# A change to a kernel

A Trainium2 kernel in Tile for eight cores. Each change is traced through the code before it is run; then its result is given, and at the end why.

## The inputs

From the reference program:

~~~python
kernel_name = 'mk_conv_attn_hybrid_d2_conv_nchw256_52d0c3'
~~~

The reference program's inputs, by name, type and shape, before any split over the cores:

~~~text
x: bfloat16 [1, 256, 48, 48]
L0_conv_Wq: bfloat16 [256, 256]
L0_conv_bq: bfloat16 [256]
L0_conv_Wk: bfloat16 [256, 256]
L0_conv_bk: bfloat16 [256]
L0_conv_Wv: bfloat16 [256, 256]
L0_conv_bv: bfloat16 [256]
L0_conv_Wo: bfloat16 [256, 256]
L0_conv_bo: bfloat16 [256]
L1_attn_W0: bfloat16 [256, 256]
L1_attn_b0: bfloat16 [256]
L1_attn_Ws: bfloat16 [256, 64]
L1_attn_bs: bfloat16 [64]
L1_attn_Wqkv: bfloat16 [256, 768]
L1_attn_bqkv: bfloat16 [768]
L1_attn_Wout: bfloat16 [256, 256]
L1_attn_bout: bfloat16 [256]
L1_ffn_Wg: bfloat16 [256, 8]
L1_ffn_bg: bfloat16 [8]
L1_ffn_W1: bfloat16 [8, 256, 1024]
L1_ffn_b1: bfloat16 [8, 1024]
L1_ffn_W2: bfloat16 [8, 1024, 256]
L1_ffn_b2: bfloat16 [8, 256]
~~~

## The kernel

This version passes the check below. Parts that the changes do not touch are left out, as marked.

~~~python
# ... lines 1 to 3 stand in the diff
from concourse.masks import make_identity
ACT = mybir.ActivationFunctionType
ALU = mybir.AluOpType
AX = mybir.AxisListType
F32 = mybir.dt.float32
BF = mybir.dt.bfloat16
I32 = mybir.dt.int32
U32 = mybir.dt.uint32
PSUM = bass.MemoryType.PSUM
GROUPS = [list(range(8))]
NPX = 2304
CAP = 128
LIMIT = 2.0 * (8.0 * 60.0) ** 2 / 1.05
T = 288
NQ = 1152
TT = 96
QT = 9
NSLOT = 81
SH = 256
XCH = ((0, 448, 288), (448, 704, 448), (1152, 704, 448), (1856, 448, 288))
def input_shard_spec():
    return {}
def kernel(tc, ins, outs):
    nc = tc.nc
    X = ins["x"].rearrange("a c h w -> (a c) (h w)")
# ... lines 29 to 32 left out
    with tc.tile_pool(name="const", bufs=1) as cp, tc.tile_pool(name="work", bufs=1) as wk, tc.tile_pool(name="psT", bufs=1, space=PSUM) as pt:
        def pj(shape, dt=F32):
            return pt.tile(shape, dt, name="pj", tag="pj")
        dum = wk.tile([1, 2], F32, name="dum")
        nc.vector.memset(dum[:], 0.0)
        nc.scalar.activation(dum[:, 1:2], dum[:, 0:1], ACT.Exp)
        rows_e = cp.tile([6, 128], BF, name="rows_e")
        nc.scalar.dma_start(out=rows_e[0:2, :], in_=w["L0_conv_bk"].rearrange("(a n) -> a n", n=128))
        nc.scalar.dma_start(out=rows_e[2:6, :].rearrange("p (d n) -> p d n", d=2), in_=w["L0_conv_bq"].rearrange("(a b n) -> a b n", b=1, n=64).broadcast_to([4, 2, 64]))
        bvb = cp.tile([128, 256], BF, name="bvb")
        nc.scalar.dma_start(out=bvb[:], in_=vec("L0_conv_bv").broadcast_to([128, 256]))
        nhalf = cp.tile([128, 3, 1], F32, name="nhalf")
        nc.vector.memset(nhalf[:], -0.5)
        xs = cp.tile([128, 2, NPX], BF, name="xs")
        for off, n, a in XCH:
            nc.sync.dma_start(out=xs[:, :, off:off + n], in_=X[:, off:off + n].rearrange("(k p) n -> p k n", p=128))
        wz = cp.tile([128, 512], BF, name="wz")
        nc.vector.memset(wz[:], 0.0)
        idb = cp.tile([128, 128], BF, name="idb")
        make_identity(nc, idb[:])
        gm = cp.tile([128, 16, 8], F32, name="gm")
        nc.gpsimd.memset(gm[:], 0.125)
        nc.gpsimd.affine_select(out=gm[:], in_=gm[:], compare_op=ALU.is_ge, fill=0.0, base=0, pattern=[[-8, 16], [0, 8]], channel_multiplier=1)
        nc.gpsimd.affine_select(out=gm[:], in_=gm[:], compare_op=ALU.is_ge, fill=0.0, base=7, pattern=[[8, 16], [0, 8]], channel_multiplier=-1)
# ... lines 57 to 59 left out
            return t
        wk_n = load2("L0_conv_Wk", 256, nc.gpsimd)
        wq_n = load2("L0_conv_Wq", 256, nc.gpsimd)
        wv_n = load2("L0_conv_Wv", 256, nc.gpsimd)
        n_act = sum(c[2] for c in XCH)
# ... lines 65 to 75 stand in the diff
        nc.gpsimd.memset(one_r[:], 1.0)
        kvo = cp.tile([128, 2, 516], BF, name="kvo")
        kva = cp.tile([128, 18, 516], BF, name="kva")
        kvs, kvg = kva[:, 0:2], [kva[:, 2:10], kva[:, 10:18]]
        def vview(t, i):
            return t[:, i, 256:516].rearrange("p (h d) -> p h d", h=4)
        for t in (kvo, kvs):
            for i in range(2):
                nc.gpsimd.memset(vview(t, i)[:, :, 64:65], 1.0)
        wo_n = load2("L0_conv_Wo", 256, nc.sync)
# ... lines 86 to 102 left out
        nc.sync.dma_start(out=bgb[:], in_=vec("L1_ffn_bg").broadcast_to([TT, 8]))
        b2n = cp.tile([8, 256], BF, name="b2n")
        nc.sync.dma_start(out=b2n[:], in_=w["L1_ffn_b2"])
        w1 = cp.tile([128, 8, 2, 1024], BF, name="w1")
        w2 = cp.tile([128, 8, 8, 256], BF, name="w2")
        junk = wk.tile([128, 512], BF, name="junk")
        stc = wk.tile([128, 4], F32, name="stc")
        aacc = [wk.tile([128, 2], F32, name="aacc%d" % c) for c in range(len(XCH) - 1)] + [stc[:, 2:4]]
        nblk = sum((n + 511) // 512 for _, n, _ in XCH)
# ... lines 112 to 133 stand in the diff
        w0T = cp.tile([128, 2, 256], BF, name="w0T")
        cole = cp.tile([128, 6], F32, name="cole")
        cols = cp.tile([128, 64], F32, name="cols")
        b0c = cp.tile([128, 2], BF, name="b0c")
        wsr = cp.tile([128, 2, 64], BF, name="wsr")
# ... lines 139 to 145 left out
        mask4 = cp.tile([128, 4, 64], BF, name="mask4")
        osb = wk.tile([128, QT, 64], BF, name="osb")
        sel0 = cp.tile([8, 128], BF, name="sel0")
        iot = cp.tile([TT, 3, 8], F32, name="iot")
        cap = cp.tile([TT, CAP], BF, name="cap")
# ... lines 151 to 156 stand in the diff
            def warm(n, ps, rhs):
                for _ in range(n):
                    nc.tensor.matmul(ps[:, 0, 0:rhs.shape[-1]], wz[:, 0:128], rhs, start=True, stop=True)
            def transpose_w(dst, src, eng, ps):
                for co in range(2):
# ... lines 162 to 192 stand in the diff
            def evac_k(dst, ps, co, eng):
                out, in_ = dst[:, :, co * 128:(co + 1) * 128], ps.rearrange("p (a n) -> p a n", a=2)
                if eng is nc.scalar:
# ... lines 196 to 239 stand in the diff
                for c in range(4):
                    u, j = divmod(4 * n + c, QT)
                    if runs and runs[-1][1] == u:
                        runs[-1][3] += 1
                    else:
                        runs.append([c, u, j, 1])
                for c, u, j, m in runs:
                    i, co = divmod(u, 2)
                    for r in range(2):
# ... lines 249 to 254 stand in the diff
                    for c in range(4):
                        u, j = divmod(4 * n + c, QT)
                        i, co = divmod(u, 2)
                        v0 = 256 + (2 * co + r) * 65
                        if j >= 7:
                            held.append((p, r, c, u, j, i, v0))
                            continue
                        for g in range(2):
                            h = slice(g * 64, g * 64 + 64)
                            nc.tensor.matmul(o[:, g, j * 65:j * 65 + 65], p[h, r, c * 128:(c + 1) * 128], key_tile(i)[h, v0:v0 + 65], start=(u == 0 and r == 0 and j == 0), stop=(u == 35 and r == 1), skip_group_check=True)
                if len(held) >= 8 or n == NSLOT - 1:
                    for p, r, c, u, j, i, v0 in held:
                        nc.tensor.matmul(o[:, 2, (j - 7) * 65:(j - 6) * 65], p[:, r, c * 128:(c + 1) * 128], key_tile(i)[:, v0:v0 + 65], start=(u == 0 and r == 0 and j == 7), stop=(u == 35 and r == 1), skip_group_check=True)
                    held.clear()
            work = {}
# ... lines 270 to 276 stand in the diff
                        nc.tensor.transpose(ps[:, m, co * 128:(co + 1) * 128], wop[:, co, m * 128:(m + 1) * 128], idb[:])
                nc.vector.tensor_copy(woT[:], ps[:])
            ksq = xs[:].rearrange("p k n -> p (k n)").rearrange("p (i n) -> p i n", n=256)
            qsq = wk.tile([128, NQ], BF, name="qsq")
            halves = cp.tile([128, 2], BF, name="halves")
# ... lines 282 to 284 left out
            def squares():
# ... lines 286 to 288 left out
                nc.gpsimd.tensor_tensor(qsq[:], qdf, qdf, ALU.mult)
                nc.gpsimd.tensor_tensor(ksq[:, 0:2], kvs[:, :, 0:256], kvs[:, :, 0:256], ALU.mult)
                for a in range(2):
                    nc.gpsimd.tensor_tensor(ksq[:, 2 + 8 * a:10 + 8 * a], kvg[a][:, :, 0:256], kvg[a][:, :, 0:256], ALU.mult)
            def norms(part):
                if part == 0:
                    nps.append(pj([128, 128]))
                    for t in range(QT):
                        nc.tensor.matmul(nps[0][:, 72 + t:73 + t], qsq[:, t * 128:(t + 1) * 128], ones[:, 0:1], start=True, stop=True)
                for i in range(6 * part, 6 * part + 6):
                    for co in range(2):
                        nc.tensor.matmul(nps[0][:, 4 * i + 2 * co:4 * i + 2 * co + 2], ksq[:, i, co * 128:(co + 1) * 128], halves[:], start=True, stop=True)
                if part == 2:
                    nc.vector.tensor_reduce(nrm[:, 0:1], nps[0][:, 0:72], AX.X, ALU.max)
                    nc.vector.tensor_reduce(nrm[:, 1:2], nps[0][:, 72:81], AX.X, ALU.max)
            def bound():
                ps = pj([1, 2, 128])
# ... lines 306 to 308 left out
                nc.vector.tensor_reduce(m2[:], ps[:], AX.X, ALU.max)
                pr = wk.tile([1, 1], F32, name="pr")
                nc.vector.tensor_tensor(pr[:], m2[:, 0, :], m2[:, 1, :], ALU.mult)
                nc.vector.tensor_single_scalar(flag[:], pr[:], LIMIT, ALU.is_le)
            def fold_s():
                ps = pj([128, 2, 64])
# ... lines 315 to 318 left out
            def center(dst, src, n):
                ps = pj([128, 1, n])
                for k in range(2):
                    nc.tensor.matmul(ps[:, 0, :], ones[:], src[:, k, :], start=k == 0, stop=k == 1)
                nc.vector.scalar_tensor_tensor(dst[:], ps[:].broadcast_to([128, 2, n]), -1.0 / 256, src[:], ALU.mult, ALU.add)
            def fold_bs():
                ps = pj([1, 64])
                for k in range(2):
                    nc.tensor.matmul(ps[:], b0c[:, k:k + 1], ws_n[:, k, :], start=k == 0, stop=k == 1)
                nc.vector.tensor_tensor(bws[:], ps[:], bs_r[:], ALU.add)
                ps = pj([TT, 64])
                nc.tensor.matmul(ps[:], ones[0:1, 0:TT], bws[:], start=True, stop=True)
                nc.vector.tensor_copy(bwsb[:], ps[:])
            def fold_qkv(c, m):
                ps = pj([128, 384])
# ... lines 334 to 336 left out
            def fold_bq(m):
                ps = pj([1, 384])
                for k in range(2):
                    nc.tensor.matmul(ps[:], b0c[:, k:k + 1], wqkv_n[:, k, m * 384:(m + 1) * 384], start=k == 0, stop=k == 1)
                nc.vector.tensor_tensor(bq2r[:, m * 384:(m + 1) * 384], ps[:], bqkv_r[:, m * 384:(m + 1) * 384], ALU.add)
            def late_cols():
                ps = pj([128, 66], BF)
                nc.tensor.transpose(ps[:], rows[:], idb[:66, :66])
                nc.vector.tensor_copy(cols[:], ps[:, 0:64])
                nc.vector.tensor_copy(b0c[:], ps[:, 64:66])
            def late_const():
# ... lines 348 to 362 left out
                nc.gpsimd.iota(cap_i[:], pattern=[[1, CAP]], base=1, channel_multiplier=0)
                nc.gpsimd.tensor_copy(cap[:], cap_i[:])
                nc.gpsimd.memset(ut[:], 1.0)
                nc.gpsimd.affine_select(out=ut[:], in_=ut[:], compare_op=ALU.is_gt, fill=0.0, base=0, pattern=[[1, TT]], channel_multiplier=-1)
                for i in range(3):
# ... lines 368 to 396 stand in the diff
                            h = slice(r * 64, r * 64 + 64)
                            nc.tensor.matmul(s[:, r, 0:256], qdf[h, j * 128:(j + 1) * 128], kc[h, 0, 0:256], start=True, stop=True)
                        nc.vector.tensor_reduce(mt[:, j, :], s[:, :, 0:256], AX.XY, ALU.max)
                    nc.vector.tensor_tensor(mx[:], mx[:], mt[:], ALU.max)
                nm = wk.tile([128, 2, 64], BF, name="nm")
                nc.vector.memset(nm[:], 0.0)
                for r in range(2):
                    nc.vector.tensor_scalar_mul(nm[:, r, 0:QT], mx[:, :, 0], -1.0)
                ps = pj([128, 128], BF)
                nc.tensor.transpose(ps[:], nm[:].rearrange("p a b -> p (a b)"), idb[:])
                nmt = wk.tile([128, 1, 128], BF, name="nmt")
                nc.vector.tensor_copy(nmt[:, 0, :], ps[:])
                pick = wk.tile([128, QT, 128], BF, name="pick")
                nc.gpsimd.memset(pick[:], 0.0)
                for r in range(2):
                    nc.gpsimd.affine_select(out=pick[:], in_=pick[:], compare_op=ALU.not_equal, fill=1.0, base=-64 * r, pattern=[[-1, QT], [0, 128]], channel_multiplier=1)
# ... lines 413 to 460 stand in the diff
                return slice(i * TT, (i + 1) * TT)
            def add_t(i, lhsT, rhs, stop=False):
                nc.tensor.matmul(ti(i), lhsT, rhs, start=False, stop=stop, skip_group_check=True)
            def add_c(c, lhsT, rhs, start=False):
                nc.tensor.matmul(accs[c][:, 0:T], lhsT, rhs, start=start, stop=False, skip_group_check=True)
            def stats(st, mv, r):
                def eps_pow(i):
                    nc.gpsimd.tensor_scalar_add(r[:, i, :], mv[:, i, 1:2], 1e-5)
                    nc.gpsimd.tensor_tensor(r[:, i, :], r[:, i, :], nhalf[0:TT, i, :], ALU.pow)
                nc.vector.bn_stats(st[:, 0, :], ti(0))
                nc.vector.bn_stats(st[:, 1, :], ti(1))
                nc.vector.bn_aggr(mv[:, 0, :], st[:, 0, :])
                eps_pow(0)
                nc.vector.bn_stats(st[:, 2, :], ti(2))
                nc.vector.bn_aggr(mv[:, 1, :], st[:, 1, :])
                eps_pow(1)
                nc.vector.bn_aggr(mv[:, 2, :], st[:, 2, :])
                eps_pow(2)
            def turn(dst, src, eng, i, pool):
                ps = pool([128, 2, TT], BF)
                for k in range(2):
# ... lines 482 to 490 stand in the diff
                    add_t(i, ones[0:1, 0:TT], bo_r[:])
# ... lines 492 to 497 stand in the diff
                    for t in range(3):
                        for a in range(2):
                            nc.tensor.matmul(ps[a * 64:(a + 1) * 64, t].rearrange("p m n -> p (m n)"), osb[:, 3 * i + t, :], idb[:, a * 64:(a + 1) * 64], start=True, stop=True)
                    (vcopy, scopy, vcopy)[i](oT[:, :, 3 * i:3 * i + 3, :].rearrange("p m t n -> p t m n"), ps[:])
                warm2(2)
# ... lines 503 to 513 left out
                tT = wk.tile([128, 2, T], BF, name="tT")
# ... lines 515 to 521 left out
                for c in range(2):
                    scopy(tT[:, c, :], accs[c][:, 0:T])
                warm2(6)
                ps = ph([TT, 3, 64])
# ... lines 526 to 528 left out
                for i in range(3):
                    nc.scalar.activation(x1[:, i, :], ti(i), ACT.Identity, bias=mv1[:, i, 0:1], scale=-1.0)
                for i in range(3):
                    nc.vector.scalar_tensor_tensor(sl[:, i, :], ps[:, i, :], r1[:, i, :], bwsb[:], ALU.mult, ALU.add)
                    nc.vector.tensor_reduce(mx[:, i, :], sl[:, i, :], AX.X, ALU.max, negate=True)
                    nc.scalar.activation(se[:, i, :], sl[:, i, :], ACT.Exp, bias=mx[:, i, :], accum_out=sm[:, i, :])
# ... lines 535 to 538 left out
                warm2(8)
                zp = pm([128, 3, 64])
                for i in range(3):
                    nc.vector.reciprocal(sm[:, i, :], sm[:, i, :])
                    nc.vector.scalar_tensor_tensor(smr[:, i, :], sm[:, i, :], -1.0, r1[:, i, :], ALU.mult, ALU.mult)
                    nc.vector.tensor_scalar(sw[:, i, :], se[:, i, :], sm[:, i, :], None, ALU.mult)
                    nc.vector.tensor_scalar(swr[:, i, :], se[:, i, :], smr[:, i, :], None, ALU.mult)
                    for c in (2, 0, 1):
                        lhsT = ones[0:TT, :] if c == 2 else x1[:, i, c * 128:(c + 1) * 128]
                        nc.tensor.matmul(zp[:, c, :], lhsT, (sw if c == 2 else swr)[:, i, :], start=i == 0 and c == 2, stop=i == 2 and c == 1, skip_group_check=True)
# ... lines 549 to 551 left out
                with tc.collective(replica_groups=GROUPS, shared_outs=[zall[:]], sems=1) as cc:
                    (recv,) = cc.sems
                    inc = cc.remote_dma_broadcast_einops(zall[:], zs[:], remote_sem=recv, repeat="R p f -> S p R f")
                    cc.wait_inc(recv, inc, acquire=[zall[:]])
                swT = wk.tile([64, T], BF, name="swT")
                ps = pm([64, T], BF)
                for i in range(3):
                    nc.tensor.transpose(ps[:, tok(i)], sw[:, i, :], idb[:TT, :TT])
                scopy(swT[:], ps[:])
                warm2(14)
                dsum, zsum = pm([128, 64]), pm([128, 2, 64])
                for r in range(8):
                    nc.tensor.matmul(dsum[:], idb[:], zall[:, r, 128:192], start=r == 0, stop=r == 7)
                for r in range(8):
                    nc.tensor.matmul(zsum[:].rearrange("p a b -> p (a b)"), idb[:], zall[:, r, 0:128], start=r == 0, stop=r == 7)
# ... lines 567 to 607 left out
                nc.vector.tensor_tensor(sd[:], sc[:], smx[:].broadcast_to([128, 4, 64]), ALU.subtract)
                scopy(vw[:, 0], vwp[0][:])
                nc.scalar.activation(sd[:], sd[:], ACT.Exp, scale=32.0 ** -0.5)
# ... lines 611 to 613 left out
                nc.vector.tensor_reduce(sz[:], sd[:], AX.X, ALU.add)
                nc.vector.reciprocal(sz[:], sz[:])
                sa = wk.tile([128, 4, 64], BF, name="sa")
                nc.vector.tensor_tensor(sa[:], sd[:], sz[:].broadcast_to([128, 4, 64]), ALU.mult)
                warm2(10)
                aT = wk.tile([128, 2, 128], BF, name="aT")
                ps = pm([128, 2, 128], BF)
                for g in range(2):
                    nc.tensor.transpose(ps[:, g, :], sa[:, 2 * g:2 * g + 2, :].rearrange("p a b -> p (a b)"), idb[:])
                vcopy(aT[:], ps[:])
                mp = pm([64, 256])
# ... lines 625 to 637 left out
                for c in range(2):
                    scopy(tT[:, c, :], accs[c][:, 0:T])
                warm2(7)
                lg = ph([TT, 3, 8])
# ... lines 642 to 644 left out
                warm2(8)
                x2 = wk.tile([TT, 3, 256], BF, name="x2")
                x2T = wk.tile([128, 2, T], BF, name="x2T")
                nmr = wk.tile([TT, 3, 1], F32, name="nmr")
                nc.vector.tensor_scalar(x2[:, 0, :], ti(0), mv2[:, 0, 0:1], r2[:, 0, :], ALU.subtract, ALU.mult)
                for i in (1, 2):
                    nc.vector.scalar_tensor_tensor(nmr[:, i, :], mv2[:, i, 0:1], -1.0, r2[:, i, :], ALU.mult, ALU.mult)
                    nc.scalar.activation(x2[:, i, :], ti(i), ACT.Identity, bias=nmr[:, i, :], scale=r2[:, i, :])
                evs = [turn(x2T, x2, scopy, i, (pm, ph, pm)[i]) for i in range(3)]
                for f in evs:
                    f()
                warm2(2)
# ... lines 657 to 659 left out
                for i in range(3):
                    nc.vector.scalar_tensor_tensor(lgs[:, i, :], lg[:, i, :], r2[:, i, :], bgb[:], ALU.mult, ALU.add)
# ... lines 662 to 668 left out
                for c in range(2):
                    nc.vector.tensor_tensor(m12[:, c], iot[:], i8f[:, :, c:c + 1].broadcast_to([TT, 3, 8]), ALU.is_equal)
                mask = wk.tile([TT, 3, 8], BF, name="mask")
                nc.vector.tensor_tensor(mask[:], m12[:, 0], m12[:, 1], ALU.add)
                dlt = wk.tile([TT, 3, 1], F32, name="dlt")
                nc.vector.tensor_tensor(dlt[:], t8[:, :, 0:1], t8[:, :, 1:2], ALU.subtract)
                dm = wk.tile([TT, 3, 8], F32, name="dm")
                nc.vector.tensor_tensor(dm[:], m12[:, 0], m12[:, 1], ALU.subtract)
                up0 = {}
                def dense_up(t):
                    hp = cyc_h([128, T])
                    for k in range(2):
# ... lines 681 to 687 stand in the diff
                        if turns[tag] % 3 == 0:
                            return pu.tile(shape, dt, name=spare, tag=spare)
                        return (pm if tag == "m" else ph)(shape, dt)
                    return f
                cyc_m, cyc_h = cyc("m", "tk0"), cyc("h", "tk1")
                dense_up(0)
                dense_up(1)
                nc.scalar.activation(dlt[:], dlt[:], ACT.Tanh, scale=0.5)
# ... lines 696 to 703 left out
                nc.vector.scalar_tensor_tensor(s1[:], rk[:, 0:3, :], 1.0, mask[:], ALU.add, ALU.mult)
                cm = wk.tile([1, 1], F32, name="cm")
                nc.vector.tensor_reduce(cm[:], rk[0:1, 3, 1:8], AX.X, ALU.max)
                fits = wk.tile([1, 1], I32, name="fits")
                def perm(s1e, shift=0.0):
                    pt_ = fp.tile([TT, 3, CAP], BF, name="perm", bufs=3)
                    for i in range(3):
                        if shift:
                            nc.vector.tensor_scalar(pt_[:, i, :], cap[:], s1e[:, i, :], -shift, ALU.subtract, ALU.is_equal)
# ... lines 713 to 715 left out
                def pick_in(pt_, eng):
# ... lines 717 to 720 left out
                    xg = fp.tile([128, 2, CAP], BF, name="xg")
                    return xg, lambda: eng(xg[:], ps[:])
                def spread_out(pt_, wcol):
# ... lines 724 to 726 left out
                    g = fp.tile([128, 1], F32, name="g")
                    nc.vector.tensor_reduce(g[:], ps[:, :, TT + wcol], AX.X, ALU.add)
                    pw = fp.tile([128, 3, TT], BF, name="pw")
                    nc.vector.tensor_scalar(pw[:], ps[:, :, 0:TT], g[:], None, ALU.mult)
                    return pw
                def expert_up(xg, w1e, bcol):
                    hs = fp.tile([128, 8, CAP], BF, name="hs")
                    for t in range(8):
                        hp = cyc_h([128, CAP])
                        for k in range(2):
                            nc.tensor.matmul(hp[:], w1e[:, k, t * 128:(t + 1) * 128], xg[:, k, :], start=k == 0, stop=k == 1)
                        nc.scalar.activation(hs[:, t, :], hp[:], ACT.Gelu, bias=bcol[:, t:t + 1])
                    return hs
                def expert_down(hs, pw, w2e):
# ... lines 741 to 743 left out
                    y = fp.tile([128, 256], BF, name="y")
# ... lines 745 to 751 left out
                nc.vector.tensor_scalar(g1[:], dlt[:], 0.5, 0.5, ALU.mult, ALU.add)
                nc.vector.tensor_tensor(dm[:], dm[:], g1[:].broadcast_to([TT, 3, 8]), ALU.mult)
                nc.vector.tensor_tensor(idw[:, :, TT:TT + 8], dm[:], m12[:, 1], ALU.add)
# ... lines 755 to 758 left out
                wdp = cyc_m([8, T], BF)
# ... lines 760 to 814 left out
            with tc.collective(replica_groups=GROUPS, shared_outs=[fall[:, 0], fall[:, 1]], sems=2) as cc:
                incs = [cc.remote_dma_broadcast_einops(fall[:, c], fo[:, c, :], remote_sem=cc.sems[c], repeat="R p f -> S p R f") for c in range(2)]
                for c in range(2):
                    cc.wait_inc(cc.sems[c], incs[c], acquire=[fall[:, c]])
            for c in range(2):
                (nc.sync, nc.scalar)[c].dma_start(out=OUT[c * 128:(c + 1) * 128, :].rearrange("p (r n) -> p r n", r=8), in_=fall[:, c])
~~~

## The check

Each version is built for the chip and then run in the instruction-level simulator with its race detector on. The run must end, and the outputs must be finite and agree with the reference within bounds. A version can fail by a data race, a semaphore race, a deadlock, NaN or inf, wrong values, a read of memory that it has not written, or a refusal by the build. The simulator fills memory that was never written with NaN and refuses most reads of bytes that still belong to an earlier tile. Tile gives a tile its slot at its first write; tiles of one tag take their slots in the order in which the code first writes them, while other ready work may be reordered; a deadlock over slots is found when the kernel is built. The race detector takes semaphore waits and drains, with what follows from them, as order. Queue order serves between TensorE's matmuls and transposes, except in the row-tile case below; on another engine it does not order a compute instruction's write after an earlier compute instruction's read, whatever the distance. It also counts as data races, when nothing orders them, two engines on one PSUM bank and 32-partition quadrant, reads included; two matmuls from different row tiles of one tiling mode into one bank and quadrant; and two Pool instructions in which different Q7 cores both read or both write the same 16 partitions, the cores being counted from each operand's start partition. A wait on an engine's compute instruction covers its earlier compute instructions. Most reads of SBUF or PSUM bytes last written under another tensor's name are refused, padding included.

## Change 1, to the kernel above

~~~diff
--- before.py
+++ after.py
@@ -1,3 +1,4 @@
+from contextlib import ExitStack
 import concourse.bass as bass
 import concourse.tile as tile
 from concourse import mybir
@@ -65,11 +66,10 @@
         gmb = cp.tile([128, 128], F32, name="gmb")
         nc.gpsimd.tensor_scalar_mul(gmb[:], gm[:].rearrange("p a b -> p (a b)"), (NPX - n_act) / NPX)
         pid = nc.sync.partition_id()
-        xc = cp.tile([128, 2, 2 * SH + T], BF, name="xc")
-        nc.sync.dma_start(out=xc[:, :, 0:SH], in_=X[:, bass.ds(pid * SH + SH, SH)].rearrange("(k p) n -> p k n", p=128))
-        nc.sync.dma_start(out=xc[:, :, 2 * SH:2 * SH + T], in_=X[:, bass.ds(pid * T, T)].rearrange("(k p) n -> p k n", p=128))
-        nc.sync.dma_start(out=xc[:, :, SH:2 * SH], in_=X[:, 0:SH].rearrange("(k p) n -> p k n", p=128))
-        xo = xc[:, :, 2 * SH:2 * SH + T]
+        xo = cp.tile([128, 2, T], BF, name="xo")
+        nc.sync.dma_start(out=xo[:], in_=X[:, bass.ds(pid * T, T)].rearrange("(k p) n -> p k n", p=128))
+        xk = cp.tile([128, 2, SH], BF, name="xk")
+        nc.sync.dma_start(out=xk[:], in_=X[:, bass.ds(pid * SH + SH, SH)].rearrange("(k p) n -> p k n", p=128))
         ones = cp.tile([128, 128], BF, name="ones")
         nc.gpsimd.memset(ones[:], 1.0)
         one_r = cp.tile([1, T], BF, name="one_r")
@@ -112,22 +112,10 @@
         b0st = wk.tile([128, nblk, 6], F32, name="b0st")
         b1st = wk.tile([128, len(XCH), 6], F32, name="b1st")
         st1 = wk.tile([128, 2], F32, name="st1")
-        blk = 0
-        for c, (off, n, a) in enumerate(XCH):
-            nc.scalar.activation(junk[:, 0:a], xs[:, 1, off:off + a], ACT.Copy, scale=1.0 / NPX, accum_out=aacc[c][:, 0:1])
-            nc.scalar.activation(junk[:, 0:a], xs[:, 1, off:off + a], ACT.Square, scale=1.0 / 48.0, accum_out=aacc[c][:, 1:2])
-            m = (n + 511) // 512
-            for j in range(m):
-                nc.vector.bn_stats(b0st[:, blk, :], xs[:, 0, off + j * (n // m):off + (j + 1) * (n // m)])
-                blk += 1
-            nc.vector.bn_stats(b1st[:, c, :], xs[:, 1, off + a:off + n])
-        for d, b in ((stc, b0st), (st1, b1st)):
-            nc.vector.bn_aggr(d[:, 0:2], b[:])
-            nc.vector.scalar_tensor_tensor(d[:, 1:2], d[:, 0:1], d[:, 0:1], d[:, 1:2], ALU.mult, ALU.add)
         xn = cp.tile([128, 2, 2 * SH + T], BF, name="xn")
         qd = cp.tile([128, QT, 4, 32], BF, name="qd")
         qdf = qd[:].rearrange("p t h n -> p (t h n)")
-        wqT = cp.tile([128, 2, 256], BF, name="wqT")
+        wqT = cp.tile([128, 2, 4, 128], BF, name="wqT")
         wkT = cp.tile([128, 2, 256], BF, name="wkT")
         wvT = cp.tile([128, 2, 256], BF, name="wvT")
         woT = cp.tile([128, 2, 256], BF, name="woT")
@@ -151,6 +139,9 @@
         ut = cp.tile([TT, TT], BF, name="ut")
         idw = cp.tile([TT, 3, TT + 8], BF, name="idw")
         idf = cp.tile([128, 128], F32, name="idf")
+        engines = {mybir.EngineType.PE, mybir.EngineType.Activation, mybir.EngineType.DVE}
+        po_ = tc.tile_pool(name="psO", bufs=1, space=PSUM, side="right")
+        po = po_.__enter__()
         with tc.tile_pool(name="psA", bufs=2, space=PSUM) as pa, tc.tile_pool(name="pexp", bufs=7) as pe:
             def big(shape=(128, 2, 512), dt=F32):
                 return pa.tile(list(shape), dt, name="s", tag="s")
@@ -162,31 +153,6 @@
                     for ci in range(2):
                         nc.tensor.transpose(ps[:, ci, co * 128:(co + 1) * 128], src[:, co, ci * 128:(ci + 1) * 128], idb[:])
                 eng(dst[:], ps[:])
-            op = pa.tile([128, 3, 512], F32, name="o", tag="o", bufs=1)
-            wps = big()
-            warm(13, wps, wz[:])
-            warm(4, wps, xs[:, 0, XCH[2][0]:XCH[2][0] + 512])
-            ps = pj([128, 6])
-            nc.tensor.matmul(ps[:], rows_e[:], idb[:6, :6], start=True, stop=True)
-            nc.vector.tensor_copy(cole[:], ps[:])
-            gps = op[:, 0, 0:4]
-            gmf = gm[:].rearrange("p a b -> p (a b)")
-            for c in range(len(XCH) - 1):
-                nc.tensor.matmul(gps[:, 2:4], gmf, aacc[c][:], start=c == 0, stop=False, skip_group_check=True)
-            nc.tensor.matmul(gps, gmf, stc[:], start=False, stop=False, skip_group_check=True)
-            nc.tensor.matmul(gps[:, 2:4], gmb[:], st1[:], start=False, stop=True, skip_group_check=True)
-            gs = wk.tile([128, 2, 2], F32, name="gs")
-            nc.vector.tensor_copy(gs[:].rearrange("p a b -> p (a b)"), gps)
-            ve = wk.tile([128, 2, 1], F32, name="gve")
-            nc.vector.tensor_tensor(ve[:], gs[:, :, 0:1], gs[:, :, 0:1], ALU.mult)
-            nc.vector.scalar_tensor_tensor(ve[:], gs[:, :, 1:2], 1e-5, ve[:], ALU.add, ALU.subtract)
-            gr = wk.tile([128, 2, 1], F32, name="gr")
-            nc.gpsimd.tensor_tensor(gr[:], ve[:], nhalf[:, 0:2, :], ALU.pow)
-            transpose_w(wkT, wk_n, nc.scalar.copy, pj([128, 2, 256], BF))
-            transpose_w(wqT, wq_n, nc.scalar.copy, big([128, 2, 256], BF))
-            transpose_w(wvT, wv_n, nc.scalar.copy, pj([128, 2, 256], BF))
-            for h in range(2):
-                nc.vector.tensor_scalar(xn[:, h], xc[:, h], gs[:, h, 0:1], gr[:, h, :], ALU.subtract, ALU.mult)
             def proj_k(ps, off, co):
                 for k in range(2):
                     nc.tensor.matmul(ps, wkT[:, k, co * 128:(co + 1) * 128], xn[:, k, off:off + SH], start=k == 0, stop=k == 1)
@@ -196,44 +162,12 @@
                     nc.scalar.activation(out, in_, ACT.Identity, bias=cole[:, co:co + 1])
                 else:
                     eng.tensor_scalar_add(out, in_, cole[:, co:co + 1])
-            def proj_v(dst, ps, off, i):
-                for k in range(2):
-                    nc.tensor.matmul(ps, xn[:, k, off + i * 128:off + (i + 1) * 128], wvT[:, k, :], start=k == 0, stop=k == 1)
-                nc.vector.tensor_tensor(vview(dst, i)[:, :, 0:64], ps.rearrange("p (h d) -> p h d", h=4), bvb[:].rearrange("p (h d) -> p h d", h=4), ALU.add)
-            sa_, sb_ = big(), big()
-            qps = [op[:, 0, 0:T], op[:, 1, 0:T], op[:, 2, 0:T], pj([128, 512])[:, 0:T]]
-            proj_k(sa_[:, 0, 0:SH], SH, 0)
-            evac_k(kvs, sa_[:, 0, 0:SH], 0, nc.vector)
-            for h in range(4):
-                for k in range(2):
-                    for d in range(2):
-                        nc.tensor.matmul(qps[h][d * 64:(d + 1) * 64, :], wqT[:, k, h * 64:(h + 1) * 64], xn[:, k, 2 * SH:2 * SH + T], start=k == 0, stop=k == 1)
-                out, in_ = qd[:, :, h, :], qps[h].rearrange("p (t n) -> p t n", n=32)
-                if h % 2 == 0:
-                    nc.scalar.activation(out, in_, ACT.Identity, bias=cole[:, 2 + h:3 + h])
-                else:
-                    nc.vector.tensor_scalar_add(out, in_, cole[:, 2 + h:3 + h])
-            for co in range(2):
-                proj_k(sb_[:, 0, co * SH:(co + 1) * SH], 0, co)
-                evac_k(kvo, sb_[:, 0, co * SH:(co + 1) * SH], co, nc.vector)
-            for i in range(2):
-                proj_v(kvo, sb_[:, 1, i * 256:(i + 1) * 256], 0, i)
-            for i in range(2):
-                proj_v(kvs, pj([128, 512])[:, 0:256], SH, i)
-            proj_k(sa_[:, 1, 0:SH], SH, 1)
-            evac_k(kvs, sa_[:, 1, 0:SH], 1, nc.vector)
-            with tc.collective(replica_groups=GROUPS, shared_outs=kvg, sems=2) as cc:
-                incs = [cc.remote_dma_broadcast_einops(kvg[i], kvo[:, i, :], remote_sem=cc.sems[i], repeat="R p f -> S p R f") for i in range(2)]
+            def proj_v(dst, ps, off):
                 for i in range(2):
-                    cc.wait_inc(cc.sems[i], incs[i], acquire=[kvg[i]])
-            nc.gpsimd.tensor_copy(w1[:, :, 0, 0:1], kvg[1][:, :, 0:1])
-            nc.gpsimd.tensor_copy(w2[:, :, 0, 0:1], kvg[1][:, :, 0:1])
-            for e in range(8):
-                nc.sync.dma_start(out=w1[:, e], in_=w["L1_ffn_W1"][e].rearrange("(k p) n -> p k n", p=128))
-                nc.sync.dma_start(out=w2[:, e], in_=w["L1_ffn_W2"][e].rearrange("(k p) n -> p k n", p=128))
-            o = pa.tile([128, 3, 512], F32, name="o", tag="o", bufs=1)
-            def key_tile(i):
-                return kva[:, i, :]
+                    for k in range(2):
+                        nc.tensor.matmul(ps[:, i * 256:(i + 1) * 256], xn[:, k, off + i * 128:off + (i + 1) * 128], wvT[:, k, :], start=k == 0, stop=k == 1)
+                for i in range(2):
+                    nc.vector.tensor_tensor(vview(dst, i)[:, :, 0:64], ps[:, i * 256:(i + 1) * 256].rearrange("p (h d) -> p h d", h=4), bvb[:].rearrange("p (h d) -> p h d", h=4), ALU.add)
             def scores(n):
                 s = big()
                 runs = []
@@ -249,6 +183,92 @@
                         h = slice(r * 64, r * 64 + 64)
                         nc.tensor.matmul(s[:, r, c * 128:(c + m) * 128], key_tile(i)[h, co * 128:(co + 1) * 128], qdf[h, j * 128:(j + m) * 128], start=True, stop=True)
                 return s
+            def key_tile(i):
+                return kva[:, i, :]
+            ss = {}
+            op = po.tile([128, 3, 512], F32, name="o", tag="o")
+            with tc.manual_schedule(engines=engines):
+                wps = big()
+                warm(13, wps, wz[:])
+                blk = 0
+                for c, (off, n, a) in enumerate(XCH):
+                    nc.scalar.activation(junk[:, 0:a], xs[:, 1, off:off + a], ACT.Copy, scale=1.0 / NPX, accum_out=aacc[c][:, 0:1])
+                    nc.scalar.activation(junk[:, 0:a], xs[:, 1, off:off + a], ACT.Square, scale=1.0 / 48.0, accum_out=aacc[c][:, 1:2])
+                    m = (n + 511) // 512
+                    for j in range(m):
+                        nc.vector.bn_stats(b0st[:, blk, :], xs[:, 0, off + j * (n // m):off + (j + 1) * (n // m)])
+                        blk += 1
+                    nc.vector.bn_stats(b1st[:, c, :], xs[:, 1, off + a:off + n])
+                for d, b in ((stc, b0st), (st1, b1st)):
+                    nc.vector.bn_aggr(d[:, 0:2], b[:])
+                for d in (stc, st1):
+                    nc.vector.scalar_tensor_tensor(d[:, 1:2], d[:, 0:1], d[:, 0:1], d[:, 1:2], ALU.mult, ALU.add)
+                warm(4, wps, xs[:, 0, XCH[2][0]:XCH[2][0] + 512])
+                ps = pj([128, 6])
+                nc.tensor.matmul(ps[:], rows_e[:], idb[:6, :6], start=True, stop=True)
+                nc.vector.tensor_copy(cole[:], ps[:])
+                gps = op[:, 0, 0:4]
+                gmf = gm[:].rearrange("p a b -> p (a b)")
+                for c in range(len(XCH) - 1):
+                    nc.tensor.matmul(gps[:, 2:4], gmf, aacc[c][:], start=c == 0, stop=False, skip_group_check=True)
+                transpose_w(wkT, wk_n, nc.scalar.copy, op[:, 1, 0:256].bitcast(BF).rearrange("p (k n) -> p k n", k=2))
+                nc.tensor.matmul(gps, gmf, stc[:], start=False, stop=False, skip_group_check=True)
+                nc.tensor.matmul(gps[:, 2:4], gmb[:], st1[:], start=False, stop=True, skip_group_check=True)
+                wqp = big()
+                for ci in range(2):
+                    for co in range(2):
+                        nc.tensor.matmul(wqp[:, ci, co * 256:(co + 1) * 256], wq_n[:, co, ci * 128:(ci + 1) * 128], idb[:].rearrange("p (h a n) -> p h a n", h=2, a=1).broadcast_to([128, 2, 2, 64]), start=True, stop=True)
+                gs = wk.tile([128, 2, 2], F32, name="gs")
+                ve = wk.tile([128, 2, 1], F32, name="gve")
+                gr = wk.tile([128, 2, 1], F32, name="gr")
+                nc.vector.tensor_copy(gs[:].rearrange("p a b -> p (a b)"), gps)
+                nc.vector.tensor_tensor(ve[:], gs[:, :, 0:1], gs[:, :, 0:1], ALU.mult)
+                nc.vector.scalar_tensor_tensor(ve[:], gs[:, :, 1:2], 1e-5, ve[:], ALU.add, ALU.subtract)
+                for h in range(2):
+                    nc.gpsimd.tensor_tensor(gr[:, h, :], ve[:, h, :], nhalf[:, h, :], ALU.pow)
+                wqf = wqT[:].rearrange("p k h n -> p k (h n)")
+                nc.scalar.copy(wqf[:, 0], wqp[:, 0])
+                nc.vector.tensor_copy(wqf[:, 1], wqp[:, 1])
+                transpose_w(wvT, wv_n, nc.scalar.copy, op[:, 2, 0:256].bitcast(BF).rearrange("p (k n) -> p k n", k=2))
+                wps = big()
+                warm(4, wps, wz[:, 0:256])
+                for h in range(2):
+                    nc.vector.tensor_scalar(xn[:, h, SH:2 * SH], xs[:, h, 0:SH], gs[:, h, 0:1], gr[:, h, :], ALU.subtract, ALU.mult)
+                    nc.vector.tensor_scalar(xn[:, h, 2 * SH:2 * SH + T], xo[:, h, :], gs[:, h, 0:1], gr[:, h, :], ALU.subtract, ALU.mult)
+                sa_ = wps
+                proj_k(sa_[:, 0, 0:SH], SH, 0)
+                evac_k(kvs, sa_[:, 0, 0:SH], 0, nc.vector)
+                for h in range(2):
+                    nc.vector.tensor_scalar(xn[:, h, 0:SH], xk[:, h, :], gs[:, h, 0:1], gr[:, h, :], ALU.subtract, ALU.mult)
+                qps = [op[:, 0, 0:T], op[:, 1, 0:T], op[:, 2, 0:T], pj([128, 512])[:, 0:T]]
+                for h in range(4):
+                    for k in range(2):
+                        nc.tensor.matmul(qps[h], wqT[:, k, h, :], xn[:, k, 2 * SH:2 * SH + T], start=k == 0, stop=k == 1)
+                    out, in_ = qd[:, :, h, :], qps[h].rearrange("p (t n) -> p t n", n=32)
+                    if h % 2 == 0:
+                        nc.scalar.activation(out, in_, ACT.Identity, bias=cole[:, 2 + h:3 + h])
+                    else:
+                        nc.vector.tensor_scalar_add(out, in_, cole[:, 2 + h:3 + h])
+                proj_k(sa_[:, 1, 0:SH], SH, 1)
+                proj_k(op[:, 0, 0:SH], 0, 0)
+                proj_k(op[:, 1, 0:SH], 0, 1)
+                evac_k(kvo, op[:, 1, 0:SH], 1, nc.scalar)
+                evac_k(kvs, sa_[:, 1, 0:SH], 1, nc.vector)
+                evac_k(kvo, op[:, 0, 0:SH], 0, nc.vector)
+                ss[0] = scores(0)
+                proj_v(kvo, pj([128, 512])[:], 0)
+                proj_v(kvs, op[:, 2, :], SH)
+                ss[1] = scores(1)
+            with tc.collective(replica_groups=GROUPS, shared_outs=kvg, sems=2) as cc:
+                incs = [cc.remote_dma_broadcast_einops(kvg[i], kvo[:, i, :], remote_sem=cc.sems[i], repeat="R p f -> S p R f") for i in range(2)]
+                for i in range(2):
+                    cc.wait_inc(cc.sems[i], incs[i], acquire=[kvg[i]])
+            nc.gpsimd.tensor_copy(w1[:, :, 0, 0:1], kvg[1][:, :, 0:1])
+            nc.gpsimd.tensor_copy(w2[:, :, 0, 0:1], kvg[1][:, :, 0:1])
+            for e in range(8):
+                nc.sync.dma_start(out=w1[:, e], in_=w["L1_ffn_W1"][e].rearrange("(k p) n -> p k n", p=128))
+                nc.sync.dma_start(out=w2[:, e], in_=w["L1_ffn_W2"][e].rearrange("(k p) n -> p k n", p=128))
+            o = po.tile([128, 3, 512], F32, name="o", tag="o")
             held = []
             def pv(n, p):
                 for r in range(2):
@@ -270,7 +290,7 @@
             def wo_T():
                 wop = wk.tile([128, 2, 256], BF, name="wop")
                 for co in range(2):
-                    nc.gpsimd.tensor_copy(wop[:, co, :].rearrange("p (m a d) -> p m a d", a=2, m=2), wo_n[:, co, :].rearrange("p (a m d) -> p m a d", a=2, m=2))
+                    nc.vector.tensor_copy(wop[:, co, :].rearrange("p (m a d) -> p m a d", a=2, m=2), wo_n[:, co, :].rearrange("p (a m d) -> p m a d", a=2, m=2))
                 ps = pj([128, 2, 256], BF)
                 for co in range(2):
                     for m in range(2):
@@ -368,29 +388,29 @@
                     nc.gpsimd.tensor_copy(idw[:, i, 0:TT], idb[0:TT, 0:TT])
             work[14] = [squares]
             for t in range(3):
-                work[32 + 2 * t] = [lambda t=t: norms(t)]
-            work[40] = [bound]
+                work[33 + 2 * t] = [lambda t=t: norms(t)]
+            work[42] = [bound]
             late = [late_cols, late_const, wo_T, lambda: transpose_w(w0T, w0_n, nc.vector.tensor_copy, pj([128, 2, 256], BF)), fold_s, lambda: center(wsf, wsr, 64), fold_bs, lambda: center(wgf, wg_n, 8)]
             late += [lambda c=c, m=m: fold_qkv(c, m) for c in range(2) for m in range(2)] + [lambda: fold_bq(0), lambda: fold_bq(1)]
             for i, f in enumerate(late):
                 work.setdefault(12 + 4 * i, []).append(f)
-            ss = {0: scores(0), 1: scores(1)}
-            for n in range(NSLOT):
-                p = pe.tile([128, 2, 512], BF, name="p")
-                nc.scalar.activation(p[:], ss.pop(n)[:], ACT.Exp, scale=0.125)
-                if n + 2 < NSLOT:
-                    ss[n + 2] = scores(n + 2)
-                pv(n, p)
-                for f in work.get(n, ()):
-                    f()
+            with tc.manual_schedule(engines=engines):
+                for n in range(NSLOT):
+                    p = pe.tile([128, 2, 512], BF, name="p")
+                    nc.scalar.activation(p[:], ss.pop(n)[:], ACT.Exp, scale=0.125)
+                    if n + 2 < NSLOT:
+                        ss[n + 2] = scores(n + 2)
+                    pv(n, p)
+                    for f in work.get(n, ()):
+                        f()
             safe = nc.values_load(flag[0:1, 0:1], min_val=0, max_val=1)
             with tc.If(safe < 1):
                 mx = wk.tile([128, QT, 1], F32, name="gmx")
                 mt = wk.tile([128, QT, 1], F32, name="gmt")
                 nc.vector.memset(mx[:], -3.0e38)
-                kc = wk.tile([128, 1, 516], BF, name="kc")
+                kc = wk.tile([128, 1, 256], BF, name="kc")
                 with tc.For_i(0, 18, 1) as t:
-                    nc.vector.tensor_copy(kc[:], kva[:, bass.ds(t, 1), :])
+                    nc.vector.tensor_copy(kc[:], kva[:, bass.ds(t, 1), 0:256])
                     for j in range(QT):
                         s = big()
                         for r in range(2):
@@ -413,48 +433,41 @@
                 nc.vector.tensor_tensor(pick[:], pick[:], nmt[:].broadcast_to([128, QT, 128]), ALU.mult)
                 pf = pick[:].rearrange("p t n -> p (t n)")
                 nc.vector.memset(o[:], 0.0)
+                kh = wk.tile([128, 1, 128], BF, name="kh")
+                vh = wk.tile([128, 1, 130], BF, name="vh")
                 with tc.For_i(0, 18, 1) as t:
-                    nc.vector.tensor_copy(kc[:], kva[:, bass.ds(t, 1), :])
-                    for co in range(2):
+                    with tc.For_i(0, 2, 1) as co:
+                        nc.vector.tensor_copy(kh[:], kva[:, bass.ds(t, 1), bass.ds(co * 128, 128)])
+                        nc.vector.tensor_copy(vh[:], kva[:, bass.ds(t, 1), bass.ds(co * 130 + 256, 130)])
                         for c in (0, 4, 8):
                             m = min(4, QT - c)
                             q = slice(c * 128, (c + m) * 128)
                             s = big()
                             for r in range(2):
                                 h = slice(r * 64, r * 64 + 64)
-                                nc.tensor.matmul(s[:, r, 0:m * 128], kc[h, 0, co * 128:(co + 1) * 128], qdf[h, q], start=True, stop=False)
+                                nc.tensor.matmul(s[:, r, 0:m * 128], kh[h, 0, :], qdf[h, q], start=True, stop=False)
                                 nc.tensor.matmul(s[:, r, 0:m * 128], ones[h, :], pf[h, q], start=False, stop=True)
                             p = pe.tile([128, 2, 512], BF, name="p")
                             nc.scalar.activation(p[:, :, 0:m * 128], s[:, :, 0:m * 128], ACT.Exp, scale=0.125)
                             for r in range(2):
-                                v0 = 256 + (2 * co + r) * 65
                                 for x in range(m):
                                     j = c + x
                                     b, y = (0, j) if j < 7 else (2, j - 7)
-                                    nc.tensor.matmul(o[:, b, y * 65:y * 65 + 65], p[:, r, x * 128:(x + 1) * 128], kc[:, 0, v0:v0 + 65], start=False, stop=False, skip_group_check=True)
-            rd = wk.tile([128, QT, 1], F32, name="rd")
-            os_ = wk.tile([128, 7, 65], F32, name="os")
-            f = "p a b -> p (a b)"
-            o2 = o[:, 2, 0:130].rearrange("p (j d) -> p j d", d=65)
-            nc.scalar.copy(os_[:].rearrange(f), o[:, 1, 0:455])
-            nc.vector.tensor_tensor(os_[:].rearrange(f), o[:, 0, 0:455], os_[:].rearrange(f), ALU.add)
-            nc.vector.reciprocal(rd[:, 0:7], os_[:, :, 64:65])
-            nc.vector.reciprocal(rd[:, 7:9], o2[:, :, 64:65])
-            nc.vector.tensor_tensor(osb[:, 0:7], os_[:, :, 0:64], rd[:, 0:7].broadcast_to([128, 7, 64]), ALU.mult)
-            nc.vector.tensor_tensor(osb[:, 7:9], o2[:, :, 0:64], rd[:, 7:9].broadcast_to([128, 2, 64]), ALU.mult)
-        with tc.tile_pool(name="psB", bufs=2, space=PSUM) as pb, tc.tile_pool(name="psU", bufs=1, space=PSUM) as pu, tc.tile_pool(name="ffn", bufs=2) as fp:
+                                    nc.tensor.matmul(o[:, b, y * 65:y * 65 + 65], p[:, r, x * 128:(x + 1) * 128], vh[:, 0, r * 65:r * 65 + 65], start=False, stop=False, skip_group_check=True)
+        with tc.tile_pool(name="psU", bufs=1, space=PSUM) as pu, tc.tile_pool(name="ffn", bufs=2) as fp, ExitStack() as late_pools:
+            tk = [pu.tile([128, 512], F32, name="tk%d" % i, tag="tk%d" % i) for i in range(2)]
+            accs = [pj([128, 512]), pu.tile([128, 512], F32, name="pu", tag="pu")]
+            turns = {"m": 0, "h": 0}
             def pm(shape, dt=F32):
                 return pb.tile(shape, dt, name="m", tag="m")
             def ph(shape, dt=F32):
-                return pb.tile(shape, dt, name="hp", tag="hp")
+                turns["p"] = turns.get("p", 0) + 1
+                return (pu, pb)[turns["p"] % 2].tile(shape, dt, name="hp", tag="hp", bufs=1)
             def warm2(n, ps=None):
                 if ps is None:
                     ps = ph([128, 256])[:]
                 for _ in range(n):
                     nc.tensor.matmul(ps, wz[:, 0:128], wz[:, 0:256], start=True, stop=True)
-            pm([128, 512]), pm([128, 512]), ph([128, 512]), ph([128, 512])
-            tk = [pu.tile([128, 512], F32, name="tk%d" % i, tag="tk%d" % i) for i in range(2)]
-            accs = [pj([128, 512]), pu.tile([128, 512], F32, name="pu", tag="pu")]
             def ti(i):
                 return tk[i // 2][0:TT, (i % 2) * 256:(i % 2) * 256 + 256]
             def tok(i):
@@ -482,9 +495,8 @@
                     nc.tensor.transpose(ps[:, k, :], src[:, i, k * 128:(k + 1) * 128], idb[:TT, :TT])
                 return lambda: eng(dst[:, :, tok(i)], ps[:])
             vcopy, scopy = nc.vector.tensor_copy, nc.scalar.copy
-            engines = {mybir.EngineType.PE, mybir.EngineType.Activation, mybir.EngineType.DVE}
             with tc.manual_schedule(engines=engines):
-                warm2(7, tk[1][:, 256:512])
+                warm2(5, tk[1][:, 256:512])
                 for i in range(3):
                     for k in range(2):
                         nc.tensor.matmul(ti(i)[:, k * 128:(k + 1) * 128], xo[:, k, tok(i)], idb[:], start=(i % 2 == 0 and k == 0), stop=False, skip_group_check=True)
@@ -492,6 +504,20 @@
                 for c in range(2):
                     add_c(c, idb[:], xo[:, c, :], start=True)
                     add_c(c, bo_r[:, c * 128:(c + 1) * 128], one_r[:])
+                rd = wk.tile([128, QT, 1], F32, name="rd")
+                os_ = wk.tile([128, 7, 65], F32, name="os")
+                f = "p a b -> p (a b)"
+                o2 = o[:, 2, 0:130].rearrange("p (j d) -> p j d", d=65)
+                nc.scalar.copy(os_[:].rearrange(f), o[:, 1, 0:455])
+                nc.vector.tensor_tensor(os_[:].rearrange(f), o[:, 0, 0:455], os_[:].rearrange(f), ALU.add)
+                nc.vector.reciprocal(rd[:, 0:7], os_[:, :, 64:65])
+                nc.vector.reciprocal(rd[:, 7:9], o2[:, :, 64:65])
+                nc.vector.tensor_tensor(osb[:, 0:7], os_[:, :, 0:64], rd[:, 0:7].broadcast_to([128, 7, 64]), ALU.mult)
+                nc.vector.tensor_tensor(osb[:, 7:9], o2[:, :, 0:64], rd[:, 7:9].broadcast_to([128, 2, 64]), ALU.mult)
+                warm2(6, pu.tile([128, 256], F32, name="hp", tag="hp", bufs=1)[:])
+            po_.__exit__(None, None, None)
+            pb = late_pools.enter_context(tc.tile_pool(name="psB", bufs=2, space=PSUM, side="right"))
+            with tc.manual_schedule(engines=engines):
                 oT = wk.tile([128, 2, QT, 32], BF, name="oT")
                 for i in range(3):
                     ps = (pm, pm, ph)[i]([128, 3, 2, 32])
@@ -681,7 +707,6 @@
                         nc.tensor.matmul(hp[:], w1[:, 0, k, t * 128:(t + 1) * 128], x2T[:, k, :], start=k == 0, stop=k == 1)
                     up0[t] = fp.tile([128, T], BF, name="hf", bufs=8)
                     nc.scalar.activation(up0[t][:], hp[:], ACT.Gelu, bias=cols[:, t:t + 1])
-                turns = {"m": 0, "h": 0}
                 def cyc(tag, spare):
                     def f(shape, dt=F32):
                         turns[tag] += 1
~~~

### Trace

**Step 1. Hunks in order.**
- Import of `ExitStack`.
- `xc` goes. `xo` [128,2,T] and `xk` [128,2,SH] arrive; the shard-0 load is dropped.
- The statistics code moves down. `wqT` becomes [128,2,4,128].
- New right-side PSUM pool `psO` (`po`); `engines` is defined earlier.
- `psA` loses its tag "o". Projections move into `tc.manual_schedule`. K/Q/V share `op`, `pj` and "s" tiles; `scores(0)` and `scores(1)` move ahead of the collective.
- `wo_T` copies move from Pool to Vector.
- `norms` moves from slots 32, 34, 36 to 33, 35, 37, and `bound` from 40 to 42. The slot loop enters `manual_schedule`.
- Fallback: `kc` is cut to 256 columns; `kh` and `vh` are new, with a dynamic `co` loop.
- Tail: `ph` alternates `pu` and `pb`; `psB` opens after `po_` closes; the o-evacuation moves into a manual section; `turns` moves up.

**Step 2. Do the PSUM banks fit?** `pj` takes 1, `o` takes 3, and "s" takes 2 x 2 = 4, which makes 8. After `psA` closes, `tk0`, `tk1`, `pu` and `hp` in `pu` take its 4. After `po_.__exit__`, `psB` needs "m" x 2 plus `hp` with `bufs=1`, which is 3. The total is again 8.

**Step 3. Is `pb` used before it exists?** The first tail section calls `warm2(5, tk[1][:, 256:512])` and `warm2(6, pu.tile(...)[:])`, both with `ps` given, so `ph` is not called there in the printed lines. The first printed `pm`/`ph` use is the `oT` loop, after `pb = late_pools.enter_context(...)`. `turns["p"]` starts at 1, which selects `pb`. Lines 86 to 102 and similar gaps do not bear on this.

**Step 4. Is the doubled query weight right?** `wqp[:, ci, co*256:(co+1)*256]` receives `wq_n` block transposed against the identity viewed as (h, a, n), with a broadcast to 2. Column co*256 + h*128 + a*64 + n holds output channel co*128 + h*64 + n. Read as `wqT[:, k, head, 128]`, head 2*co+h carries its 64 channels twice. `rows_e[2:6]` carries the bias twice as well. Each output is 256 fp32 in one bank; the second `start=True` clears bits, not data, as the Trainium skill's PSUM page states, and neither block accumulates later. The values agree with the old two-half write.

**Step 5. Are the group statistics still right with transposes interleaved?** `gps` lies in bank 0 of `op`. The `wkT` transpose writes `op[:, 1, 0:256].bitcast(BF)`, bank 1, and `wvT` writes bank 2, so neither touches bank 0's bits. Columns 2:4 get `start` at c=0; `stc` then adds there and overwrites columns 0:2, whose bits are clear. The transposes write BF, the input dtype, in runs of 128 elements.

**Step 6. Normalised inputs.** `xn[:, h, SH:2*SH]` now comes from `xs[:, h, 0:SH]`, which is X[:, 0:SH], the bytes the dropped load fetched. XCH chunk 0 covers columns 0 to 447, so they are written. `xk` and `xo` are filled by their DMAs under their own names. `ksq` later overwrites `xs`, through the same tile, so the write follows the read by Tile's tracking.

**Step 7. Slots in the first manual section, in code order.** "s": `wps` slot 0, `wqp` slot 1, second `wps` (`sa_`) slot 0 after the `warm(4, ...)` matmuls, `scores(0)` slot 1 after the two `wqp` copies, `scores(1)` slot 0 after both `evac_k(kvs, ...)`. Every release comes earlier in code. `pj`: [128,6], then `qps[3]`, then `proj_v(kvo)`, each read out before the next is written. `scores(0)` uses u=0, i=0, co=0, which are `kvs` columns written by the first `evac_k`. No cycle appears here.

**Step 8. Slot loop: "s" and "p".** At n, the exp reads s(n) before `scores(n+2)` takes its slot. `held` gets entries from n=1 (j=7) and n=2 (j=8), then at n=4 (j=7, 8), reaching 8; p tiles 1 to 4 are alive, within 7 buffers. The first write of `o` waits for `op`, last read by `proj_v(kvs, op[:, 2, :], SH)`, which comes earlier. These close.

**Step 9. Slot loop: "pj", `bufs=1`.** `norms(0)` does `nps.append(pj([128, 128]))`; the same tile is written in parts 1 and 2 and read by `tensor_reduce(nrm...)` at `part == 2`. Its life is therefore n=33 to n=37. `late` sits at 12 + 4*i: `late_cols` 12, `late_const` 16, `wo_T` 20, `w0T` 24, `fold_s` 28, `center` 32, `fold_bs` 36, `center` 40, then 44 to 64. Does any fall inside 33 to 37? Index 6, `fold_bs`, runs at n=36, and its first line is `ps = pj([1, 64])`, followed by a TensorE matmul into it.

So the code order on TensorE is:
- n=33 and 35: matmuls into `nps[0]`;
- n=36: `fold_bs` matmul, first write of a new "pj" tile, needing the only slot;
- n=37: `norms(2)` matmuls into `nps[0]`, then the Vector reductions, the last accesses to it.

The slot is freed only after all accessors of `nps[0]`, the n=37 ones included.

**Step 10. Did the old placement have this overlap, and what saved it?** At 32 the old list held `norms(0)` then `center`, which also takes `pj`; at 36 `norms(2)` stood before `fold_bs`. The `center` write had to wait, but TensorE work outside a manual section may be reordered, so norms(1) and norms(2) could go ahead. Now the loop stands in `with tc.manual_schedule(engines=engines)` with PE, Activation and DVE named, where the written order is kept. Moving to 33 clears `center` at 32 and moves `norms(2)` behind `fold_bs`. TensorE then stops at the `fold_bs` matmul, waiting for a release that depends on TensorE instructions behind it. That is a cycle.

**Step 11. Could another copy of the slot break it?** `psT` has `bufs=1`, `pj` always uses tag "pj", and nothing printed reassigns `work[36]` or reorders `late`. The left-out lines 282 to 284 presumably hold `nps` itself; the printed `nps[0]` uses fix its lifetime regardless.

**Step 12. Remaining places.** `bound` at 42 comes after 40's `center`, with no overlap. In the fallback, `vh` takes columns 256 + co*130 for 130, and `r*65` inside it equals the old `v0`. The moved `wo_T` copies on Vector read and write SBUF only. The moved evacuation takes one PSUM input per Vector instruction: bank 0 against `os_` in SBUF.

**Step 13. Weighing.** The projection, banks and tail follow through. The certain fault on the printed order is the "pj" cycle at slots 36 and 37, independent of timing, and met at build, before any data is computed. The remaining doubt is whether the manual section holds strict order for these engines. The forecast is a slot deadlock.

Verdict before the run: it deadlocks (chance of passing: 9 in 100).

### Result

The version deadlocked.

~~~text
concourse.bass_interp.DeadlockException: Deadlock detected!
Tile pj_1225 (needed by I-1226, InstMatmult from kernel.py::347) is waiting for a slot of tag 'pj' (without tag= or offset=, a tile's tag is its name) of pool 'psT' (bufs=1); all of that tag's slots are held by pj_1126.
If the tiles on a line above must be live at the same time, raise bufs= for their tag or give some of them another tag.
Core 0, ins I-1227, InstMatmult from kernel.py::347 deadlocked waiting for instruction I-1226, InstMatmult from kernel.py::347 to start in instruction I-1227
Core 0, ins I-1228, InstTensorTensor from kernel.py::348 deadlocked waiting for instruction I-1227, InstMatmult from kernel.py::347 to complete in instruction I-1228
Core 0, ins I-1230, InstMatmult from kernel.py::350 deadlocked waiting for instruction I-1228, InstTensorTensor from kernel.py::348 to complete in instruction I-1230
Core 0, ins I-1230, InstMatmult from kernel.py::350 deadlocked waiting for instruction I-1227, InstMatmult from kernel.py::347 to start in instruction I-1230
Core 0, ins I-1230, InstMatmult from kernel.py::350 deadlocked waiting for instruction I-1226, InstMatmult from kernel.py::347 to start in instruction I-1230
Core 0, ins I-1231, InstTensorCopy from kernel.py::351 deadlocked waiting for instruction I-1230, InstMatmult from kernel.py::350 to complete in instruction I-1231
Core 0, ins I-1231, InstTensorCopy from kernel.py::351 deadlocked waiting for instruction I-1226, InstMatmult from kernel.py::347 to start in instruction I-1231
Core 0, ins I-1231, InstTensorCopy from kernel.py::351 deadlocked waiting for instruction I-1228, InstTensorTensor from kernel.py::348 to start in instruction I-1231
Core 0, ins I-1235, InstMatmult from kernel.py::184 deadlocked waiting for instruction I-1230, InstMatmult from kernel.py::350 to start in instruction I-1235
Core 0, ins I-1236, InstMatmult from kernel.py::184 deadlocked waiting for instruction I-1235, 
~~~

## Trying a fix

Steps 9 and 10 found this: pj_1225, needed by I-1226 at line 347, is the `fold_bs` tile at slot 36, and pj_1126 is `nps[0]`. The message is cut at I-1236. All three `norms` parts must fit between slots 32 and 36.

~~~diff
--- before.py
+++ after.py
@@ -389,5 +389,5 @@
             work[14] = [squares]
             for t in range(3):
-                work[33 + 2 * t] = [lambda t=t: norms(t)]
+                work[33 + t] = [lambda t=t: norms(t)]
             work[42] = [bound]
             late = [late_cols, late_const, wo_T, lambda: transpose_w(w0T, w0_n, nc.vector.tensor_copy, pj([128, 2, 256], BF)), fold_s, lambda: center(wsf, wsr, 64), fold_bs, lambda: center(wgf, wg_n, 8)]
~~~

Norms at 33, 34 and 35 follow the `center` of slot 32 and put both reductions before `fold_bs` at 36, so the one "pj" slot is free by then in written order. No space is added. The squares of slot 14 run on Pool and wait on nothing in these slots. The remaining risk is a second fault in the tail or the fallback, which the deadlock hid; the rotation of "hp" there counts out as before. Chance of passing: 84 in 100.

The patched version passed the check.

The run confirms that with `norms` at 33, 34 and 35 the build orders the whole kernel, and the outputs pass in the simulator; the patched version was not run on a chip. The patch cures the fault and gives up only the spacing between the parts. The cause's "must fit between slots 32 and 36" is too strong: slots 37 to 39 are free of `late` items too. Lines 286 to 288, inside `squares`, are left out, so what the try says of the squares rests in part on lines that are not printed.

## Why change 1 failed

The rule that decides the case: a tile takes its slot at its first write, and a section that keeps an engine's written order lets nothing of that section on that engine pass that write, so the release of the old tile of a one-slot tag must not depend on anything written behind that write on that engine in that section. It comes from the check's text and the message.

The kernel before the change had `norms(2)` before `fold_bs` at 36. `center` at 32 did fall inside the tile's life, but that loop was not manual, so later ready matmuls could pass it.

On a chip. The build stops while the instructions are being ordered, so no program exists and nothing reaches a chip.

The trace in hindsight. Steps 9 and 10 decided it, and they hold. The result settles the doubt left in step 13, whether the manual section holds TensorE to the written order: the message has later matmuls waiting for earlier ones to start. Step 11 guessed at left-out lines 282 to 284 for `nps`; the printed uses carry the finding without them. Steps 2 to 8 and 12 found no second fault, and the patched version, which keeps those parts of the change and `bound` at 42, agrees as far as the simulator goes.

To carry over. When a loop is moved into a manual schedule, or its work items are moved to other trips, list for each tag the trips from a tile's first write to its last use, and check that no first write that would need more slots than the tag has stands, on an engine whose order is kept, in front of an instruction that the release of a slot depends on.
